# A change to a kernel

A Trainium2 kernel in raw Bass. Each change is traced through the code before it is run; then its result is given, and at the end why.

## The reference

~~~python
import numpy as np
import jax
import jax.numpy as jnp
def _softmax(x, axis=-1):
    return jax.nn.softmax(x, axis=axis)
def _gelu(x):
    return jax.nn.gelu(x, approximate=True)
def _silu(x):
    return jax.nn.silu(x)
def _sigmoid(x):
    return jax.nn.sigmoid(x)
def _layernorm(x, axis=-1, eps=1e-05):
    m = jnp.mean(x, axis=axis, keepdims=True)
    v = jnp.var(x, axis=axis, keepdims=True)
    return (x - m) / jnp.sqrt(v + eps)
def _scatter_add(tgt, idx, src, axis=0):
    return tgt.at[idx].add(src)
def _segment_sum(src, seg, n):
    return jax.ops.segment_sum(src, seg, n)
kernel_name = 'mk_sandwich_d1_jaxref_r4_d1c13b'
def setup_inputs(seed: int=0):
    np.random.seed(seed)
    _w = jnp.asarray
    def _L0_attn_setup():
        import jax, jax.numpy as jnp
        import numpy as np
        EMBED_DIM = 512
        NUM_HEADS = 16
        HEAD_DIM = EMBED_DIM // NUM_HEADS
        WINDOW = 128
        THETA = 10000.0
        def _rope_cos_sin(seq_len, dim, dtype):
            inv_freq = 1.0 / THETA ** (jnp.arange(0, dim, 2, dtype=jnp.float32) / dim)
            t = jnp.arange(seq_len, dtype=jnp.float32)
            angles = t[:, None] * inv_freq[None, :]
            angles = jnp.repeat(angles, 2, axis=-1)
            return (jnp.cos(angles).astype(dtype), jnp.sin(angles).astype(dtype))
        def _rotate_half(x):
            x2 = x.reshape(*x.shape[:-1], x.shape[-1] // 2, 2)
            rot = jnp.stack([-x2[..., 1], x2[..., 0]], axis=-1)
            return rot.reshape(x.shape)
        key = jax.random.key(seed)
        k1, k2, k3, k4 = jax.random.split(key, 4)
        x = jax.random.normal(k1, (2, 512, EMBED_DIM), dtype=jnp.float32)
        scale = 1.0 / np.sqrt(EMBED_DIM)
        W_qkv = jax.random.normal(k2, (EMBED_DIM, 3 * EMBED_DIM), dtype=jnp.float32) * scale
        W_out = jax.random.normal(k3, (EMBED_DIM, EMBED_DIM), dtype=jnp.float32) * scale
        b_out = jax.random.normal(k4, (EMBED_DIM,), dtype=jnp.float32) * 0.01
        return {'x': x, 'W_qkv': W_qkv, 'W_out': W_out, 'b_out': b_out}
    _L0_attn_in = _L0_attn_setup()
    def _L0_ffn_setup():
        import jax, jax.numpy as jnp
        import numpy as np
        D_MODEL = 512
        D_EXPERT = 2048
        EPS = 1e-08
        def ternary_quant(w):
            scale = jnp.mean(jnp.abs(w)) + EPS
            q = jnp.clip(jnp.round(w / scale), -1.0, 1.0) * scale
            return w + jax.lax.stop_gradient(q - w)
        key = jax.random.key(seed)
        k_x, k_up, k_gate, k_down = jax.random.split(key, 4)
        std_in = 1.0 / np.sqrt(D_MODEL)
        std_exp = 1.0 / np.sqrt(D_EXPERT)
        return {'x': jax.random.normal(k_x, (4, 512, D_MODEL), dtype=jnp.float32), 'W_up': jax.random.normal(k_up, (D_EXPERT, D_MODEL), dtype=jnp.float32) * std_in, 'W_gate': jax.random.normal(k_gate, (D_EXPERT, D_MODEL), dtype=jnp.float32) * std_in, 'W_down': jax.random.normal(k_down, (D_MODEL, D_EXPERT), dtype=jnp.float32) * std_exp}
    _L0_ffn_in = _L0_ffn_setup()
    _d = {'L0_attn_x': _L0_attn_in['x'], 'L0_attn_W_qkv': _L0_attn_in['W_qkv'], 'L0_attn_W_out': _L0_attn_in['W_out'], 'L0_attn_b_out': _L0_attn_in['b_out'], 'L0_ffn_W_up': _L0_ffn_in['W_up'], 'L0_ffn_W_gate': _L0_ffn_in['W_gate'], 'L0_ffn_W_down': _L0_ffn_in['W_down']}
    _x0 = _d['L0_attn_x']
    _d['L0_attn_x'] = jax.random.normal(jax.random.fold_in(jax.random.key(seed), 1), (2, 2048, 512), dtype=_x0.dtype)
    del _x0
    return _d
def reference(L0_attn_x, L0_attn_W_qkv, L0_attn_W_out, L0_attn_b_out, L0_ffn_W_up, L0_ffn_W_gate, L0_ffn_W_down):
    def _L0_attn_ref(x, W_qkv, W_out, b_out):
        import jax, jax.numpy as jnp
        import numpy as np
        EMBED_DIM = 512
        NUM_HEADS = 16
        HEAD_DIM = EMBED_DIM // NUM_HEADS
        WINDOW = 128
        THETA = 10000.0
        def _rope_cos_sin(seq_len, dim, dtype):
            inv_freq = 1.0 / THETA ** (jnp.arange(0, dim, 2, dtype=jnp.float32) / dim)
            t = jnp.arange(seq_len, dtype=jnp.float32)
            angles = t[:, None] * inv_freq[None, :]
            angles = jnp.repeat(angles, 2, axis=-1)
            return (jnp.cos(angles).astype(dtype), jnp.sin(angles).astype(dtype))
        def _rotate_half(x):
            x2 = x.reshape(*x.shape[:-1], x.shape[-1] // 2, 2)
            rot = jnp.stack([-x2[..., 1], x2[..., 0]], axis=-1)
            return rot.reshape(x.shape)
        b, l, e = x.shape
        qkv = jnp.einsum('ble,ef->blf', x, W_qkv)
        qkv = qkv.reshape(b, l, NUM_HEADS, HEAD_DIM, 3)
        qkv = jnp.moveaxis(qkv, (4, 2), (0, 2))
        q, k, v = (qkv[0], qkv[1], qkv[2])
        cos, sin = _rope_cos_sin(l, HEAD_DIM, x.dtype)
        q = q * cos + _rotate_half(q) * sin
        k = k * cos + _rotate_half(k) * sin
        i = jnp.arange(l)[:, None]
        j = jnp.arange(l)[None, :]
        mask = (j <= i) & (j >= i - WINDOW)
        scale = 1.0 / np.sqrt(HEAD_DIM)
        scores = jnp.einsum('bhid,bhjd->bhij', q, k) * scale
        scores = jnp.where(mask, scores, jnp.finfo(scores.dtype).min)
        attn = jax.nn.softmax(scores, axis=-1)
        out = jnp.einsum('bhij,bhjd->bhid', attn, v)
        out = jnp.moveaxis(out, 1, 2).reshape(b, l, e)
        return jnp.einsum('ble,ef->blf', out, W_out) + b_out
    def _L0_ffn_ref(x, W_up, W_gate, W_down):
        import jax, jax.numpy as jnp
        import numpy as np
        D_MODEL = 512
        D_EXPERT = 2048
        EPS = 1e-08
        def ternary_quant(w):
            scale = jnp.mean(jnp.abs(w)) + EPS
            q = jnp.clip(jnp.round(w / scale), -1.0, 1.0) * scale
            return w + jax.lax.stop_gradient(q - w)
        wu = ternary_quant(W_up)
        wg = ternary_quant(W_gate)
        wd = ternary_quant(W_down)
        up = jnp.einsum('bsd,ed->bse', x, wu)
        gate = jnp.einsum('bsd,ed->bse', x, wg)
        hidden = jax.nn.silu(up) * gate
        return jnp.einsum('bse,de->bsd', hidden, wd)
    x = L0_attn_x
    x = x + _layernorm(_L0_attn_ref(_layernorm(x, axis=-1), L0_attn_W_qkv, L0_attn_W_out, L0_attn_b_out), axis=-1)
    x = x + _layernorm(_L0_ffn_ref(_layernorm(x, axis=-1), L0_ffn_W_up, L0_ffn_W_gate, L0_ffn_W_down), axis=-1)
    return x
_drawn_inputs = setup_inputs
def setup_inputs(seed=0):
    import zlib
    import numpy as np
    out = dict(_drawn_inputs(seed))
    spreads = {}
    factors = {}
    for name, (base, spread) in spreads.items():
        noise = np.random.default_rng([zlib.crc32(name.encode()), seed]).standard_normal(out[name].shape)
        drawn = base * np.exp(spread * noise) if base else spread * noise
        out[name] = jnp.asarray(drawn.astype(out[name].dtype))
    for name, factor in factors.items():
        out[name] = (out[name] * factor).astype(out[name].dtype)
    return out
~~~

## The kernel

This version passes the check below. Parts that the changes do not touch are left out, as marked.

~~~python
from contextlib import ExitStack
import numpy as np
import concourse.bass as bass
from concourse import mybir
P = 128
F32 = mybir.dt.float32
F16 = mybir.dt.float16
F8 = mybir.dt.float8e4
I32 = mybir.dt.int32
ALU = mybir.AluOpType
ACT = mybir.ActivationFunctionType
AX = mybir.AxisListType
D = 512
H = 16
# ... lines 15 to 18 left out
TOK = BATCH * SEQ
MT = 512
NM = TOK // MT
TT = MT // P
DC = D // P
FC = F // P
NG = H // 4
STEPS = TT * 2
UNITS = NG * STEPS
# ... lines 28 to 33 left out
XN_SCALE = 2.0 ** 10
H_SCALE = 2.0 ** -3
# ... lines 36 to 42 stand in the diff
ALL_PAIRS = HALVES * PAIRS
HELD = 4
DOWN_LAG = 2
FF_FIRST = 58
BY_PE = FF_FIRST
TAIL = ALL_UNITS + LAG + 2
END = FF_FIRST + 2 * (ALL_PAIRS + DOWN_LAG) + 8
# ... lines 50 to 52 left out
PIECES = D * F // P // PIECE
AHEAD = 4
SUM_FIRST = 2
# ... lines 56 to 61 stand in the diff
    [("Q", 2, (2, 3))],
    [("K", 2, (0, 1))],
    [("K", 2, (2, 3))],
    [("V", 1, (0, 1))],
# ... lines 66 to 86 left out
    [("Q", 1, (0, 1))],
    [("Q", 1, (2, 3)), ("K", 1, (0,))],
    [("K", 1, (1, 2, 3))],
    [("OT", 0, ()), ("OT", 1, ())],
# ... lines 91 to 96 stand in the diff
                for u in range(19)] + [
    [("T", 0, ()), ("T", 1, ())],
    [("T", 2, ()), ("T", 3, ())],
    [("Q", 0, (0, 1))],
# ... lines 101 to 114 left out
def tile_of(kind, idx, i):
    if kind == "Y" or (kind, idx) == ("OT", 3):
        return i - 1
    if kind == "T" or kind == "V" and idx == 0 or kind in ("Q", "K") and idx <= 1:
        return i + 1
    return i
def pieces_at(s):
# ... lines 122 to 131 stand in the diff
STARTS = [[] for _ in range(END)]
for _s in range(END):
# ... lines 134 to 139 left out
NUMBER = {job: n for n, job in enumerate(JOBS)}
assert [j for e in ENDS for j in e] == JOBS[len(BEFORE):]
ENDED = {job: s for s, e in enumerate(ENDS) for job in e}
def last_with_three_banks():
    return max(n for n, job in enumerate(JOBS) if job in PREPARED or ENDED[job] <= FF_FIRST - 3)
THREE = last_with_three_banks()
BANK, PRIOR = [], []
# ... lines 147 to 152 stand in the diff
    jobs = []
    q, odd = divmod(s - FF_FIRST, 2)
# ... lines 155 to 168 left out
def at_least(engine, semaphore, value):
    if value > 0:
        engine.wait_ge(semaphore, value)
# ... lines 172 to 175 left out
def layer(nc, x, w_qkv, w_out, b_out, w_up, w_gate, w_down, cos_t, sin_t, bands, ident_in, out):
    with ExitStack() as ctx:
        def sb(name, shape, dt=F32):
            return ctx.enter_context(nc.sbuf_tensor(name, shape, dt))
        def ps(name):
            return ctx.enter_context(nc.psum_tensor(name, [P, 512], F32))
        def sem(name):
            return ctx.enter_context(nc.semaphore(name))
# ... lines 184 to 190 left out
        ident = sb("ident", [P, P])
        minus_half = sb("minus_half", [P, TT])
        bias_bc = sb("bias_bc", [P, D])
        cosT = sb("cosT", [P, MT])
        sinT = sb("sinT", [P, MT])
        band = sb("band", [P, 2 * P])
        band0 = sb("band0", [P, 2 * P])
# ... lines 198 to 204 stand in the diff
        Qp = sb("Qp", [P, 2, 4, MT], F16)
        Kp = sb("Kp", [P, 2, 4, MT], F16)
# ... lines 207 to 216 stand in the diff
        oT = sb("oT", [P, NG, MT])
        y_sb = sb("y_sb", [P, 2, D])
# ... lines 219 to 241 left out
        w_scale, neg_score_scale, o_scale = (sb(n, [P, 1]) for n in ("w_scale", "neg_score_scale", "o_scale"))
# ... lines 243 to 249 left out
        S_ps = [ps("S0"), ps("S1")]
# ... lines 251 to 264 left out
        set_up, wmax_parts_done, wmax_done, wmax_spread, scales = (
            sem("set_up"), sem("wmax_parts_done"), sem("wmax_done"), sem("wmax_spread"), sem("scales"))
        score_done, logit_done, exp_done, pt_done = sem("score_done"), sem("logit_done"), sem("exp_done"), sem("pt_done")
        p_hi_done, p_lo_done, av_done = sem("p_hi_done"), sem("p_lo_done"), sem("av_done")
        o_read, o_inv, o_norm = sem("o_read"), sem("o_inv"), sem("o_norm")
        job_full = sem("job_full")
        cos_done, swap_done, v_hi_done, v_lo_done = (
            sem("cos_done"), sem("swap_done"), sem("v_hi_done"), sem("v_lo_done"))
        xnT_done, oT_done, y_copied = sem("xnT_done"), sem("oT_done"), sem("y_copied")
        sin_done, rot_done, r_hi_done, r_lo_done = sem("sin_done"), sem("rot_done"), sem("r_hi_done"), sem("r_lo_done")
        x_stats, x_mv, x_var, x_rstd, x_shift, xn_done = (
            sem("x_stats"), sem("x_mv"), sem("x_var"), sem("x_rstd"), sem("x_shift"), sem("xn_done"))
        y_stats, y_mv, y_var, y_rstd, y_shift = (
            sem("y_stats"), sem("y_mv"), sem("y_var"), sem("y_rstd"), sem("y_shift"))
        yn_done, x1_done = sem("yn_done"), sem("x1_done")
        f_stats, f_mv, f_var, f_rstd, f_shift, xf_done = (
            sem("f_stats"), sem("f_mv"), sem("f_var"), sem("f_rstd"), sem("f_shift"), sem("xf_done"))
        xs_hi_done, xs_lo_done = sem("xs_hi_done"), sem("xs_lo_done")
        up_done, gate_done, sig_done, su_done, hid_done = (
            sem("up_done"), sem("gate_done"), sem("sig_done"), sem("su_done"), sem("hid_done"))
        h_hi_done, h_lo_done, down_done = sem("h_hi_done"), sem("h_lo_done"), sem("down_done")
        z_copied, z_stats, z_mv, z_var, z_pow, z_rstd, z_shift, z_done, o_done = (
            sem("z_copied"), sem("z_stats"), sem("z_mv"), sem("z_var"), sem("z_pow"), sem("z_rstd"),
            sem("z_shift"), sem("z_done"), sem("o_done"))
# ... lines 289 to 297 stand in the diff
                at_least(engine, swap_done, 2 * (tile * NG + idx) + (1 if kind == "Q" else 2))
            elif kind == "V":
                at_least(engine, v_lo_done, tile * NG + idx + 1)
            elif kind == "OT":
# ... lines 302 to 326 left out
        def weights(n, begin):
# ... lines 328 to 330 left out
            first, at = divmod(begin, cols)
# ... lines 332 to 334 left out
        def load_for_sum(engine, m):
# ... lines 336 to 340 left out
            engine.dma_start(where, weights(n, k * PIECE)).then_inc(sum_loaded[m % 4], 16)
        def cut_chunk(c):
            return cut_raw[cut_home(c // 2)][:, c % 2 * CHUNK:(c % 2 + 1) * CHUNK]
        block = ctx.enter_context(nc.Block())
# ... lines 345 to 351 stand in the diff
                at_least(sp, stored[k], 16 * (tile // 2))
# ... lines 353 to 374 left out
            def turn(U):
                at_least(sp, av_done, U + 1 - TURNED)
                sp.wait_ge(p_lo_done, U + 1)
# ... lines 378 to 383 stand in the diff
                at_least(sp, q_packed, 64 * n)
                sp.dma_start(spill[0].rearrange("s p t -> p s t"), split[:, 0]).then_inc(q_spilled, 16)
            def pack_q(i, g):
                n = i * NG + g
# ... lines 388 to 392 left out
            def spill_k(i, g):
# ... lines 394 to 397 left out
            def pack_k(i, g):
# ... lines 399 to 411 left out
            def load_tables(tile):
                sp.wait_ge(cos_done, 2 * NG * tile)
                sp.wait_ge(sin_done, 2 * NG * tile)
                sp.dma_start(cosT[:], cos_t[tile]).then_inc(table_in, 16)
                sp.dma_start(sinT[:], sin_t[tile]).then_inc(table_in, 16)
            moves = {0: [(spill_k, 1, 0)], 1: [(pack_k, 1, 0)],
                     2: [(carry_k, 0, 0)], 4: [(spill_q, 2, 0)], 5: [(pack_q, 2, 0), (carry_v, 0, 0)],
                     6: [(spill_k, 2, 0)], 8: [(pack_k, 2, 0)],
                     10: [(carry_k, 1, 0)], 13: [(carry_v, 1, 0)],
                     16: [(spill_q, 3, 0)], 17: [(pack_q, 3, 0)], 18: [(spill_k, 3, 0)], 19: [(pack_k, 3, 0)],
                     20: [(carry_k, 2, 0)], 21: [(carry_v, 2, 0)],
# ... lines 423 to 428 stand in the diff
            for part in range(2):
# ... lines 430 to 447 left out
            spill_k(0, 1)
            pack_q(0, 1)
            pack_k(0, 1)
            sp.dma_start(bias_bc[:], b_out.rearrange("(a n) -> a n", a=1).to_broadcast([P, D])).then_inc(bias_in, 16)
# ... lines 452 to 460 stand in the diff
                    load_tables(i + 1)
# ... lines 462 to 483 left out
        def _(pool):
            pool.memset(minus_half[:], -0.5).then_inc(set_up, 1)
# ... lines 486 to 492 left out
            def rstd_of_x(i):
                pool.wait_ge(x_mv, TT * (i + 1))
# ... lines 495 to 501 stand in the diff
            def rstd_of_y(i, t):
                n = i * TT + t + 1
                pool.wait_ge(y_mv, n)
                pool.tensor_scalar(var_y[:, t:t + 1], mv_y[:, t, 1:2], EPS, None, ALU.add).then_inc(y_var, 1)
                pool.tensor_scalar(minus_mean_y[:, t:t + 1], mv_y[:, t, 0:1], -1.0, None, ALU.mult).then_inc(y_var, 1)
                pool.wait_ge(y_var, 2 * n - 1)
                pool.tensor_tensor(rstd_y[:, t:t + 1], var_y[:, t:t + 1], minus_half[:, t:t + 1],
                                   ALU.pow).then_inc(y_rstd, 1)
                pool.wait_ge(y_rstd, n)
                pool.wait_ge(y_var, 2 * n)
                pool.tensor_tensor(shift_y[:, t:t + 1], minus_mean_y[:, t:t + 1], rstd_y[:, t:t + 1],
                                   ALU.mult).then_inc(y_shift, 1)
# ... lines 514 to 545 left out
            def add(i, a, g):
# ... lines 547 to 550 left out
            def layer_norm(i, t):
                pool.wait_ge(x_shift, i + 1)
                pool.tensor_scalar(x_in[:, t, :], x_in[:, t, :], rstd_x[:, t:t + 1], shift_x[:, t:t + 1],
                                   ALU.mult, ALU.add).then_inc(xn_done, 1)
            def y_normalise(n):
                t = n % TT
                pool.wait_ge(y_shift, n + 1)
                pool.tensor_scalar(y_sb[:, n % 2, :], y_sb[:, n % 2, :], rstd_y[:, t:t + 1], shift_y[:, t:t + 1],
                                   ALU.mult, ALU.add).then_inc(yn_done, 1)
            def low(i, a, g):
                n = 2 * (i * NG + g) + a + 1
                pool.wait_ge(r_hi_done, n)
                pool.tensor_tensor(split[:, a, 1], rot[:, a, :], split[:, a, 0], ALU.subtract).then_inc(r_lo_done, 1)
            def normalise(K):
# ... lines 565 to 571 stand in the diff
            def residual(n):
                k = n % (2 * TT)
                pool.wait_ge(x1_loaded[k], 16 * (n // (2 * TT) + 1))
                pool.wait_ge(yn_done, n + 1)
                pool.tensor_tensor(X1[:, k, :], X1[:, k, :], y_sb[:, n % 2, :], ALU.add).then_inc(x1_done, 1)
# ... lines 577 to 599 left out
            for s in range(END):
# ... lines 601 to 606 left out
                for kind, g, tile in ENDS[s]:
                    if kind in ("Q", "K"):
                        times_sin(tile, "QK".index(kind), g)
                        add(tile, "QK".index(kind), g)
                if s % 2 == 0 and 0 <= s - LAG - 1 < ALL_UNITS:
# ... lines 612 to 618 stand in the diff
                        y_normalise(tile * TT + t)
                for kind, t, tile in ENDS[s - 1] if s >= 1 else ():
                    if kind == "Y":
                        rstd_of_y(tile, t)
                for kind, t, tile in ENDS[s - 4] if s >= 4 else ():
                    if kind == "Y":
                        residual(tile * TT + t)
                q = (s - FF_FIRST) // 2 - 1
                if s % 2 == 0 and 0 <= q < ALL_PAIRS - 1:
# ... lines 628 to 634 stand in the diff
                            if half == HALVES - 1:
                                power_of_z(half * HT + t)
# ... lines 637 to 641 left out
        def _(act):
            def empty(job):
                kind, g, tile = job
                number = NUMBER[job]
                bank = J_ps[BANK[number]]
                n = tile * NG + g
                if kind == "V":
                    act.wait_ge(job_full, number + 1)
# ... lines 650 to 652 left out
                    if tile == 0:
                        nc.scalar.activation(Vp[:, g % 2, :, :, 0:HD], src, ACT.Identity,
                                             scale=w_scale[:]).then_inc(v_hi_done, 1)
                    else:
# ... lines 657 to 663 stand in the diff
                    if tile == 0:
                        nc.scalar.activation(xnT[:, :, g * P:(g + 1) * P], src, ACT.Copy).then_inc(xnT_done, 1)
# ... lines 666 to 671 stand in the diff
                n = tile * NG + g
                act.wait_ge(rot_done, 2 * n + a + 1)
                at_least(act, (q_spilled, k_spilled)[a], 16 * n)
                nc.scalar.activation(split[:, a, 0], rot[:, a, :], ACT.Copy).then_inc(r_hi_done, 1)
# ... lines 676 to 683 stand in the diff
                    act.wait_ge(pt_done, U + 1)
                    at_least(act, av_done, U + 1 - TURNED)
                    nc.scalar.activation(turned[:, U % TURNED, 0:4, :].rearrange("p c q -> p (c q)"), PT_ps[U % 2][:],
                                         ACT.Copy, scale=P_SCALE).then_inc(p_hi_done, 1)
                else:
                    act.wait_ge(exp_done, U + 1)
# ... lines 690 to 696 stand in the diff
                nc.scalar.activation(x_in[:, t, :], x_in[:, t, :], ACT.Identity,
                                     bias=shift_x[:, t:t + 1], scale=rstd_x[:, t:t + 1]).then_inc(xn_done, 1)
            def y_normalise(n):
                t = n % TT
                act.wait_ge(y_shift, n + 1)
                nc.scalar.activation(y_sb[:, n % 2, :], y_sb[:, n % 2, :], ACT.Identity,
                                     bias=shift_y[:, t:t + 1], scale=rstd_y[:, t:t + 1]).then_inc(yn_done, 1)
            def ff_layer_norm(n):
# ... lines 705 to 709 left out
                nc.scalar.activation(xf[:], X1[:, n % (2 * TT), :], ACT.Identity,
                                     bias=shift_f[:, t:t + 1], scale=rstd_f[:, t:t + 1]).then_inc(xf_done, 1)
# ... lines 712 to 716 left out
            def gate_curve(q):
                act.wait_ge(up_done, q + 1)
                at_least(act, hid_done, q - 1)
                nc.scalar.activation(sig[:, q % 2, :], FF_ps[FF_BANK[FF_NUMBER[("U", q)]]][:], ACT.Tanh,
                                     scale=sig_scale[:]).then_inc(sig_done, 1)
# ... lines 722 to 730 left out
            def z_normalise(n):
# ... lines 732 to 737 left out
                nc.scalar.activation(y2[:, t, :], src, ACT.Identity,
                                     bias=shift_z[:, t:t + 1], scale=rstd_z[:, t:t + 1]).then_inc(z_done, 1)
            def absolute_sum(m):
                act.wait_ge(sum_loaded[m % 4], 16 * (m // 4 + 1))
                piece = sum_raw[:, m % 4, :]
                nc.scalar.activation(piece, piece, ACT.Abs,
                                     accum_out=partial[:, m // PIECES, m % PIECES:m % PIECES + 1]).then_inc(abs_done, 1)
            def sign(c):
# ... lines 746 to 748 left out
                nc.scalar.activation(flat[n][:, at], cut_chunk(c), ACT.Sign,
                                     bias=minus_rounder[:], saturate=False).then_inc(cut_done, 1)
# ... lines 751 to 766 left out
            for s in range(END):
# ... lines 768 to 774 left out
                for job in ENDS[s - 2] if s >= 2 else ():
                    if job[0] in ("Q", "K"):
# ... lines 777 to 784 stand in the diff
                for m in sums_at(s):
# ... lines 786 to 791 left out
                for half in range(HALVES):
                    first = ff_first_slot(half)
# ... lines 794 to 805 left out
        def _(dve):
# ... lines 807 to 813 left out
            def empty(job):
                kind, g, tile = job
                number = NUMBER[job]
                bank = J_ps[BANK[number]]
# ... lines 818 to 832 left out
                elif kind == "V":
                    dve.wait_ge(v_hi_done, n + 1)
                    src = bank[:].rearrange("p (t h d) -> p t h d", t=TT, h=4)
                    if tile == 0:
                        nc.vector.scalar_tensor_tensor(Vp[:, g % 2, :, :, VALUES:VALUES + HD], src, w_scale[:],
                                                       Vp[:, g % 2, :, :, 0:HD],
                                                       ALU.mult, ALU.subtract).then_inc(v_lo_done, 1)
# ... lines 840 to 842 left out
                elif kind == "Y":
                    m = tile * TT + g
                    if m == 0:
# ... lines 846 to 852 stand in the diff
                at = slice(n, n + 1)
                dve.wait_ge(job_full, number + 1)
                nc.vector.tensor_reduce(total[:, at], bank[:, 0:PIECES], AX.X, ALU.add).then_inc(total_done, 1)
                dve.wait_ge(total_done, n + 1)
                nc.vector.tensor_scalar(w_mean[:, at], total[:, at], 1.0 / (D * F), 1e-8,
                                        ALU.mult, ALU.add).then_inc(mean_done, 1)
                dve.wait_ge(mean_done, n + 1)
                nc.vector.reciprocal(inv_mean[:, at], w_mean[:, at]).then_inc(inverses, 1)
                if n == 2:
                    nc.vector.tensor_scalar(sig_scale[:], w_mean[:, 0:1], 0.5 / XN_SCALE, None, ALU.mult).then_inc(means, 1)
                    nc.vector.tensor_tensor(mean_prod[:, 0:1], w_mean[:, 0:1], w_mean[:, 1:2], ALU.mult).then_inc(means, 1)
                    dve.wait_ge(means, 2)
                    nc.vector.tensor_tensor(mean_prod[:, 1:2], mean_prod[:, 0:1], w_mean[:, 2:3], ALU.mult).then_inc(means, 1)
                    dve.wait_ge(means, 3)
# ... lines 867 to 882 stand in the diff
                if U < BY_PE:
                    nc.vector.scalar_tensor_tensor(turned[:, U % TURNED, 4:8, :].rearrange("p c q -> p (c q)"),
                                                   PT_ps[U % 2][:], P_SCALE,
                                                   turned[:, U % TURNED, 0:4, :].rearrange("p c q -> p (c q)"),
# ... lines 887 to 893 stand in the diff
                dve.wait_ge(av_done, 2 * K + 2)
                at_least(dve, o_norm, K - 1)
                nc.vector.tensor_reduce(
                    o_raw[:, K % 2],
                    O_ps[:, 0:4 * 2 * VALUES].rearrange("p (h s d) -> p h d s", h=4, s=2),
                    AX.X, ALU.add).then_inc(o_read, 1)
                dve.wait_ge(o_read, K + 1)
                nc.vector.reciprocal(rinv[:, K % 2, :], o_raw[:, K % 2, :, HD]).then_inc(o_inv, 1)
            def y_statistics(n):
                t = n % TT
                dve.wait_ge(y_copied, n + 1)
                nc.vector.bn_stats(st_y[:, t, :], y_sb[:, n % 2, :]).then_inc(y_stats, 1)
# ... lines 906 to 1000 left out
            for s in range(END):
# ... lines 1002 to 1004 left out
                for job in ENDS[s]:
# ... lines 1006 to 1011 stand in the diff
                    if 4 <= u < 4 + TT:
# ... lines 1013 to 1015 left out
                for kind, t, tile in ENDS[s - 1] if s >= 1 else ():
                    if kind == "Y":
                        y_statistics(tile * TT + t)
# ... lines 1019 to 1025 stand in the diff
                        if s == first + 2 * (PAIRS + DOWN_LAG) - 2 + t + 1 and half < HALVES - 1:
                            z_statistics(half * HT + t)
                q, odd = divmod(s - FF_FIRST, 2)
# ... lines 1029 to 1041 left out
        def _(pe):
# ... lines 1043 to 1062 left out
            def transpose_probs(U):
                pe.wait_ge(exp_done, U + 1)
# ... lines 1065 to 1071 stand in the diff
                g, t, pair = u // STEPS, u // 2 % TT, u % 2
                if u % STEPS == 0:
                    pe.wait_ge(v_lo_done, i * NG + g + 1)
                if U < BY_PE:
                    pe.wait_ge(p_lo_done, U + 1)
                else:
                    pe.wait_ge(p_turned[U % TURNED], 16 * ((U - BY_PE) // TURNED + 1))
# ... lines 1079 to 1091 left out
            def work(kind, g, tile, chunks):
                dst = J_ps[BANK[NUMBER[(kind, g, tile)]]]
                e = None
                if kind == "V":
# ... lines 1096 to 1102 stand in the diff
                                          W[:, 2, c, g * P:(g + 1) * P], start=(c == 0), stop=(c == DC - 1))
                    return e if TT - 1 in chunks else None
                if kind in ("Q", "K"):
# ... lines 1106 to 1112 stand in the diff
                    return e if DC - 1 in chunks else None
# ... lines 1114 to 1120 stand in the diff
                    return e if NG - 1 in chunks else None
# ... lines 1122 to 1124 left out
                if kind == "OT":
                    pe.wait_ge(o_norm, (tile * NG + g + 1) * TT)
                    src = [o_n[:, g, t].rearrange("p h d -> p (h d)") for t in range(TT)]
                else:
                    pe.wait_ge(xn_done, tile * TT + g + 1)
# ... lines 1130 to 1220 left out
    for first, mask in zip((True, False), masks):
# ... lines 1222 to 1247 left out
~~~

## The check

Each version is built for the chip and then run in the instruction-level simulator with its race detector on. The run must end, and the outputs must be finite and agree with the reference within bounds. A version can fail by a data race, a semaphore race, a deadlock, NaN or inf, wrong values, a read of memory that it has not written, or a refusal by the build. The simulator fills memory that was never written with NaN and refuses most reads of bytes that still belong to an earlier tile.

## Change 1, to the kernel above

~~~diff
--- before.py
+++ after.py
@@ -36,7 +36,7 @@
 NEG = -1.0e38
 LAG = 3
 LEAD = 2
-PROBS, PARTS, TURNED = 4, 2, 4
+PARTS, TURNED = 2, 4
 HT = 2
 HALVES = 2 * NM
 PAIRS = FC // 2
@@ -56,6 +56,9 @@
 CUT_FIRST = 9
 CUT_SLOWLY = 12
 EARLY = 56
+FEWER_PROBS = 60
+T_BY_DMA, OT_BY_DMA = 3, 1
+U16 = mybir.dt.uint16
 ROUNDER = 1.5 * 2.0 ** 23
 FILLER = [
     [("Q", 2, (0, 1))],
@@ -91,6 +94,44 @@
     [("OT", 2, ()), ("V", 0, (0, 1))],
     [("V", 0, (2, 3))],
 ]
+LATER_FILLER = [
+    [("Q", 2, (0, 1))],
+    [("Q", 2, (2, 3))],
+    [("K", 2, (0, 1))],
+    [("K", 2, (2, 3))],
+    [("V", 1, (0, 1))],
+    [("V", 1, (2, 3))],
+    [("Q", 3, (0, 1))],
+    [("Q", 3, (2, 3))],
+    [("Y", 0, (0, 1))],
+    [("Y", 0, (2, 3))],
+    [("Y", 1, (0, 1))],
+    [("Y", 1, (2, 3))],
+    [("K", 3, (0, 1))],
+    [("K", 3, (2, 3))],
+    [("V", 2, (0, 1))],
+    [("V", 2, (2, 3))],
+    [("Y", 2, (0, 1))],
+    [("Y", 2, (2, 3)), ("V", 3, (0,))],
+    [("V", 3, (1, 2, 3))],
+    [("Y", 3, (0, 1))],
+    [("Y", 3, (2, 3))],
+    [("Q", 0, (0, 1, 2))],
+    [("Q", 0, (3,)), ("K", 0, (0, 1))],
+    [("K", 0, (2, 3))],
+    [("Q", 1, (0, 1))],
+    [("Q", 1, (2, 3))],
+    [("K", 1, (0, 1))],
+    [("K", 1, (2, 3))],
+    [("V", 0, (0,))],
+    [("V", 0, (1,))],
+    [("V", 0, (2,))],
+    [("V", 0, (3,))],
+]
+SPLIT_X = [11, 13, 15, 17]
+MERGE_X = [19, 19, 20, 20]
+SPLIT_O = [28, 30, 32, 36]
+MERGE_O = [30, 32, 34, 38]
 FIRST_JOBS = [("Q", 2), ("K", 2), ("V", 1), ("Q", 3), ("K", 3), ("V", 2), ("V", 3)]
 FIRST_CHUNKS = [(kind, idx, c) for kind, idx in FIRST_JOBS for c in range(TT)]
 FIRST_FILLER = [[(kind, idx, (c,)) for n, (kind, idx, c) in enumerate(FIRST_CHUNKS) if n * 2 // 3 == u]
@@ -122,10 +163,22 @@
     i, u = divmod(s, UNITS)
     if i > NM:
         return []
-    table = FILLER if i else FIRST_FILLER
+    table = FIRST_FILLER if i == 0 else FILLER if i == 1 else LATER_FILLER
     pieces = [(kind, idx, tile_of(kind, idx, i), chunks) for kind, idx, chunks in table[u]]
     sums = [("M", SUM_SLOTS[s], 0, ())] if s in SUM_SLOTS else []
+    pieces = [p for p in pieces if not turned_by_dma(p[0], p[2])]
     return sums + [p for p in pieces if 0 <= p[2] < NM and not (i == 0 and (p[2] < 0 or p[:3] in PREPARED))]
+def turned_by_dma(kind, tile):
+    return kind == "T" and tile >= T_BY_DMA or kind == "OT" and tile >= OT_BY_DMA
+def planes_at(s, slots_x, slots_o):
+    i, u = divmod(s, UNITS)
+    x = [("T", t, i + 1) for t in range(TT) if u == slots_x[t]]
+    o = [("OT", g, tile) for tile in range(NM) for g in range(NG) if s == tile * UNITS + slots_o[g]]
+    return [job for job in x + o if job[2] < NM and turned_by_dma(job[0], job[2])]
+def prob_home(U):
+    return U % 4 if U < FEWER_PROBS else U % 3
+def prob_prior(U):
+    return max((V for V in range(max(0, U - 4), U) if prob_home(V) == prob_home(U)), default=None)
 PREPARED = [(kind, idx, 0) for kind, idx in BEFORE]
 JOBS = list(PREPARED)
 ENDS = [[] for _ in range(END)]
@@ -147,6 +200,8 @@
 for _n in range(len(JOBS)):
     BANK.append(_n % 3 if _n <= THREE else [b for b in (0, 1) if b != (BANK[-1] if BANK[-1] < 2 else BANK[-2])][0])
     PRIOR.append(max((m for m in range(_n) if BANK[m] == BANK[_n]), default=None))
+SPLITS = [job for s in range(END) for job in planes_at(s, SPLIT_X, SPLIT_O)]
+SPLIT_NUMBER = {job: n for n, job in enumerate(SPLITS)}
 def ff_first_slot(half):
     return FF_FIRST + 2 * PAIRS * half
 def ff_jobs_at(s):
@@ -198,7 +253,8 @@
         x_in = sb("x_in", [P, TT, D])
         xnT = sb("xnT", [P, DC, MT])
         st_x, mv_x = sb("st_x", [P, TT, 6]), sb("mv_x", [P, TT, 2])
-        var_x, rstd_x, minus_mean_x, shift_x = (sb(n, [P, TT]) for n in ("var_x", "rstd_x", "minus_mean_x", "shift_x"))
+        var_x, rstd_x, minus_mean_x, shift_x, pow_x = (
+            sb(n, [P, TT]) for n in ("var_x", "rstd_x", "minus_mean_x", "shift_x", "pow_x"))
         rot = sb("rot", [P, 2, MT])
         swp = sb("swp", [P, MT])
         split = sb("split", [P, 2, 2, MT], F16)
@@ -207,10 +263,11 @@
         Kc = sb("Kc", [P, H, P], F16)
         Vp = sb("Vp", [P, 2, TT, 4, 2 * VALUES], F16)
         Vc = sb("Vc", [P, H, 2 * VALUES], F16)
-        prob = sb("prob", [P, PROBS, 2, 2 * P])
-        peak = sb("peak", [P, PROBS, 2])
+        prob = sb("prob", [P, 4, 2, 2 * P])
+        peak = sb("peak", [P, 4, 2])
         parts = sb("parts", [P, PARTS, 2, 4 * P], F16)
         turned = sb("turned", [P, TURNED, 8, P], F16)
+        planes = prob[:, 3].rearrange("p h k -> p (h k)")
         o_raw = sb("o_raw", [P, 2, 4, VALUES])
         rinv = sb("rinv", [P, 2, 4])
         o_n = sb("o_n", [P, NG, TT, 4, HD])
@@ -289,9 +346,44 @@
         abs_done, total_done, mean_done, inverses, rounded, cut_done, means = (
             sem("abs_done"), sem("total_done"), sem("mean_done"), sem("inverses"), sem("rounded"),
             sem("cut_done"), sem("means"))
+        split_done, planes_turned, x_merged, x_merged_act, o_merged = (
+            sem("split_done"), sem("planes_turned"), sem("x_merged"), sem("x_merged_act"), sem("o_merged"))
+        x_pow = sem("x_pow")
         tables_scaled, last_lo_done = sem("tables_scaled"), sem("last_lo_done")
         x_rows = x.rearrange("b (n p) d -> p (b n) d", p=P)
         out_rows = out.rearrange("b (n p) d -> p (b n) d", p=P)
+        def words(job):
+            kind, g, tile = job
+            return x_in[:, g, :] if kind == "T" else o_n[:, g].rearrange("p t h d -> p (t h d)")
+        def merged(engine, job):
+            kind, g, tile = job
+            if kind == "OT":
+                engine.wait_ge(o_merged, (tile - OT_BY_DMA) * NG + g + 1)
+            else:
+                engine.wait_ge(x_merged_act if g % 2 else x_merged, (tile - T_BY_DMA) * 2 + g // 2 + 1)
+        def used(engine, job):
+            if turned_by_dma(job[0], job[2]):
+                merged(engine, job)
+            else:
+                engine.wait_ge(job_full, NUMBER[job] + 1)
+        def x_turned(engine, tile):
+            engine.wait_ge(xnT_done, TT * min(tile + 1, T_BY_DMA))
+            if tile >= T_BY_DMA:
+                merged(engine, ("T", 2, tile))
+                merged(engine, ("T", 3, tile))
+        def merge(job):
+            kind, g, tile = job
+            halves = words(job).bitcast(U16).rearrange("p (s c q) -> p c q s", s=2, c=4)
+            if kind == "T":
+                return xnT[:].bitcast(U16).rearrange("p c (t q s) -> p t c q s", t=TT, s=2)[:, g], halves
+            return oT[:, g, :].bitcast(U16).rearrange("p (c q s) -> p c q s", c=4, s=2), halves
+        def may_merge(engine, job):
+            kind, g, tile = job
+            engine.wait_ge(planes_turned, 16 * (SPLIT_NUMBER[job] + 1))
+            if kind == "T":
+                engine.wait_ge(job_full, NUMBER[("V", NG - 1, tile - 1)] + 1)
+            else:
+                engine.wait_ge(job_full, NUMBER[("Y", TT - 1, tile - 1)] + 1)
         def emptied(engine, job):
             kind, idx, tile = job
             if kind in ("Q", "K"):
@@ -345,7 +437,8 @@
         @block.sync
         def _(sp):
             def load_x(tile, t):
-                at_least(sp, job_full, NUMBER[("T", t, tile - 1)] + 1 if tile else 0)
+                if tile:
+                    used(sp, ("T", t, tile - 1))
                 sp.dma_start(x_in[:, t, :], x_rows[:, tile * TT + t, :]).then_inc(x_loaded[t], 16)
             def load_x1(tile, t):
                 k = tile % 2 * TT + t
@@ -378,6 +471,10 @@
                 sp.dma_start_transpose(out=turned[:, U % TURNED],
                                        in_=parts[:, U % PARTS].rearrange("p s k -> p (s k)")
                                        ).then_inc(p_turned[U % TURNED], 16)
+            def turn_planes(job):
+                sp.wait_ge(split_done, SPLIT_NUMBER[job] + 1)
+                sp.dma_start_transpose(out=words(job).bitcast(F16).rearrange("p (b q) -> p b q", q=P),
+                                       in_=planes.bitcast(F16)).then_inc(planes_turned, 16)
             def spill_q(i, g):
                 n = i * NG + g
                 sp.wait_ge(r_lo_done, 2 * n + 1)
@@ -423,6 +520,9 @@
                      24: [(spill_q, 0, 1)], 25: [(spill_k, 0, 1), (pack_q, 0, 1)], 26: [(pack_k, 0, 1)],
                      27: [(carry_k, 3, 0)], 29: [(carry_v, 3, 0)],
                      30: [(spill_q, 1, 1)], 31: [(pack_q, 1, 1)]}
+            later = {16: [], 10: [(spill_q, 3, 0)], 15: [(pack_q, 3, 0)], 17: [(spill_k, 3, 0)], 18: [(pack_k, 3, 0)],
+                     19: [], 30: [(spill_q, 1, 1)]}
+            later[10] += moves[10]
             for t in range(TT):
                 load_x(0, t)
             sp.dma_start(ident[:], ident_in).then_inc(ident_loaded, 16)
@@ -452,9 +552,11 @@
             sp.dma_start(Wo[:], w_out.rearrange("(c p) n -> p c n", p=P)).then_inc(wo_in, 16)
             for s in range(END):
                 i, u = divmod(s, UNITS)
+                for job in planes_at(s - 1, SPLIT_X, SPLIT_O):
+                    turn_planes(job)
                 if BY_PE <= s < ALL_UNITS:
                     turn(s)
-                for move, g, ahead in moves.get(u, ()):
+                for move, g, ahead in later[u] if i >= 2 and u in later else moves.get(u, ()):
                     if i + ahead < NM and s >= 2:
                         move(i + ahead, g)
                 if u == 19 and i + 1 < NM:
@@ -495,7 +597,13 @@
                 pool.tensor_scalar(var_x[:], mv_x[:, :, 1], EPS, None, ALU.add).then_inc(x_var, 1)
                 pool.tensor_scalar(minus_mean_x[:], mv_x[:, :, 0], -1.0, None, ALU.mult).then_inc(x_var, 1)
                 pool.wait_ge(x_var, 2 * i + 1)
-                pool.tensor_tensor(rstd_x[:], var_x[:], minus_half[:], ALU.pow).then_inc(x_rstd, 1)
+                if i < T_BY_DMA:
+                    pool.tensor_tensor(rstd_x[:], var_x[:], minus_half[:], ALU.pow).then_inc(x_rstd, 1)
+                else:
+                    pool.wait_ge(scales, 7)
+                    pool.tensor_tensor(pow_x[:], var_x[:], minus_half[:], ALU.pow).then_inc(x_pow, 1)
+                    pool.wait_ge(x_pow, i - T_BY_DMA + 1)
+                    pool.tensor_scalar(rstd_x[:], pow_x[:], w_scale[:], None, ALU.mult).then_inc(x_rstd, 1)
                 pool.wait_ge(x_rstd, i + 1)
                 pool.wait_ge(x_var, 2 * i + 2)
                 pool.tensor_tensor(shift_x[:], minus_mean_x[:], rstd_x[:], ALU.mult).then_inc(x_shift, 1)
@@ -565,7 +673,7 @@
                 i, k = divmod(K, UNITS // 2)
                 g, t = divmod(k, TT)
                 if t == 0 and i:
-                    pool.wait_ge(job_full, NUMBER[("OT", g, i - 1)] + 1)
+                    used(pool, ("OT", g, i - 1))
                 pool.wait_ge(o_inv, K + 1)
                 pool.tensor_tensor(o_n[:, g, t, :, :], o_raw[:, K % 2, :, 0:HD],
                                    rinv[:, K % 2, :].unsqueeze(2).to_broadcast([P, 4, HD]), ALU.mult).then_inc(o_norm, 1)
@@ -612,7 +720,7 @@
                     normalise((s - LAG - 1) // 2)
                 if u == 9 and i + 1 < NM:
                     rstd_of_x(i + 1)
-                if 11 <= u < 11 + TT and s < EARLY:
+                if 11 <= u < 11 + TT and s < EARLY and i + 1 < NM:
                     layer_norm(i + 1, u - 11)
                 for kind, t, tile in ENDS[s - 3] if 3 <= s else ():
                     if kind == "Y" and s - 3 < EARLY:
@@ -628,7 +736,7 @@
                     hidden_low(q)
                 for half in range(HALVES):
                     first = ff_first_slot(half)
-                    if s == first - 10:
+                    if s == first - 9:
                         rstd_of_half(half)
                     for t in range(HT):
                         if s == first + 2 * (PAIRS + DOWN_LAG) - 2 + t + 2:
@@ -657,7 +765,7 @@
                         nc.scalar.activation(Vp[:, g % 2, :, :, 0:HD], src, ACT.Copy).then_inc(v_hi_done, 1)
                 elif kind == "OT":
                     act.wait_ge(job_full, number + 1)
-                    nc.scalar.activation(oT[:, g, :], bank[:], ACT.Identity, scale=o_scale[:]).then_inc(oT_done, 1)
+                    nc.scalar.activation(oT[:, g, :], bank[:], ACT.Copy).then_inc(oT_done, 1)
                 elif kind == "T":
                     act.wait_ge(job_full, number + 1)
                     src = bank[:].rearrange("p (c q) -> p c q", c=DC)
@@ -666,6 +774,24 @@
                     else:
                         nc.scalar.activation(xnT[:, :, g * P:(g + 1) * P], src, ACT.Identity,
                                              scale=w_scale[:]).then_inc(xnT_done, 1)
+            def split_words(job):
+                kind, g, tile = job
+                number = SPLIT_NUMBER[job]
+                if kind == "T":
+                    act.wait_ge(xn_done, tile * TT + g + 1)
+                else:
+                    act.wait_ge(o_norm, (tile * NG + g + 1) * TT)
+                if number:
+                    act.wait_ge(planes_turned, 16 * number)
+                else:
+                    act.wait_ge(p_lo_done, FEWER_PROBS)
+                nc.scalar.activation(planes.bitcast(U16).rearrange("p (s n) -> p s n", s=2),
+                                     words(job).bitcast(U16).rearrange("p (n s) -> p s n", s=2),
+                                     ACT.Copy).then_inc(split_done, 1)
+            def merge_words(job):
+                may_merge(act, job)
+                out, halves = merge(job)
+                nc.scalar.activation(out, halves, ACT.Copy).then_inc(x_merged_act, 1)
             def rotated_high(job):
                 kind, g, tile = job
                 a = "QK".index(kind)
@@ -676,8 +802,8 @@
             def exp(U):
                 act.wait_ge(logit_done, U + 1)
                 for a in range(2):
-                    e = nc.scalar.activation(prob[:, U % PROBS, a, :], prob[:, U % PROBS, a, :], ACT.Exp,
-                                             bias=peak[:, U % PROBS, a:a + 1], scale=-1.0)
+                    e = nc.scalar.activation(prob[:, prob_home(U), a, :], prob[:, prob_home(U), a, :], ACT.Exp,
+                                             bias=peak[:, prob_home(U), a:a + 1], scale=-1.0)
                 e.then_inc(exp_done, 1)
             def p_high(U):
                 if U < BY_PE:
@@ -690,7 +816,7 @@
                     k = U - PARTS
                     if k >= BY_PE:
                         act.wait_ge(p_turned[k % TURNED], 16 * ((k - BY_PE) // TURNED + 1))
-                    nc.scalar.activation(parts[:, U % PARTS, 0, :], prob[:, U % PROBS].rearrange("p h k -> p (h k)"),
+                    nc.scalar.activation(parts[:, U % PARTS, 0, :], prob[:, prob_home(U)].rearrange("p h k -> p (h k)"),
                                          ACT.Copy, scale=P_SCALE).then_inc(p_hi_done, 1)
             def layer_norm(i, t):
                 act.wait_ge(x_shift, i + 1)
@@ -777,8 +903,13 @@
                         rotated_high(job)
                 if s == 0:
                     rotated_high(("K", 1, 0))
-                if 11 <= u < 11 + TT and i + 1 < NM and s >= EARLY:
-                    layer_norm(i + 1, u - 11)
+                if 10 <= u < 10 + TT and i + 1 < NM and s >= EARLY:
+                    layer_norm(i + 1, u - 10)
+                for job in planes_at(s, SPLIT_X, SPLIT_O):
+                    split_words(job)
+                for job in planes_at(s, MERGE_X, MERGE_O):
+                    if job[0] == "T" and job[1] % 2:
+                        merge_words(job)
                 for kind, t, tile in ENDS[s - 3] if s >= 3 else ():
                     if kind == "Y" and s - 3 >= EARLY:
                         y_normalise(tile * TT + t)
@@ -846,7 +977,8 @@
                         dve.wait_ge(bias_in, 16)
                     dve.wait_ge(job_full, number + 1)
                     at_least(dve, x1_done, m - 1)
-                    nc.vector.tensor_tensor(y_sb[:, m % 2, :], bank[:], bias_bc[:], ALU.add).then_inc(y_copied, 1)
+                    nc.vector.scalar_tensor_tensor(y_sb[:, m % 2, :], bank[:], o_scale[:], bias_bc[:],
+                                                   ALU.mult, ALU.add).then_inc(y_copied, 1)
                 elif kind == "M":
                     mean_of(g, number, bank)
             def mean_of(n, number, bank):
@@ -867,16 +999,21 @@
                     nc.vector.tensor_scalar(y_scale[:], mean_prod[:, 1:2], 1.0 / H_SCALE, None, ALU.mult).then_inc(means, 1)
                     dve.wait_ge(means, 4)
                     nc.vector.tensor_tensor(y_scale_sq[:], y_scale[:], y_scale[:], ALU.mult).then_inc(means, 1)
+            def merge_words(job):
+                may_merge(dve, job)
+                out, halves = merge(job)
+                nc.vector.tensor_copy(out, halves).then_inc(x_merged if job[0] == "T" else o_merged, 1)
             def logits(U):
                 i, u = divmod(U, UNITS)
                 mask = band0 if u // 2 % TT == 0 and i % PER_BATCH == 0 else band
                 dve.wait_ge(score_done, U + 1)
-                at_least(dve, p_lo_done, U + 1 - PROBS)
+                if prob_prior(U) is not None:
+                    dve.wait_ge(p_lo_done, prob_prior(U) + 1)
                 for a in range(2):
                     e = nc.vector.tensor_tensor_reduce(
-                        out=prob[:, U % PROBS, a, :], in0=S_ps[U % 2][:, a * 2 * P:(a + 1) * 2 * P],
+                        out=prob[:, prob_home(U), a, :], in0=S_ps[U % 2][:, a * 2 * P:(a + 1) * 2 * P],
                         in1=mask[:], scale=neg_score_scale[:], scalar=3.0e38,
-                        op0=ALU.add, op1=ALU.min, accum_out=peak[:, U % PROBS, a:a + 1])
+                        op0=ALU.add, op1=ALU.min, accum_out=peak[:, prob_home(U), a:a + 1])
                 e.then_inc(logit_done, 1)
             def p_low(U):
                 dve.wait_ge(p_hi_done, U + 1)
@@ -887,7 +1024,7 @@
                                                    ALU.mult, ALU.subtract).then_inc(p_lo_done, 1)
                 else:
                     nc.vector.scalar_tensor_tensor(parts[:, U % PARTS, 1, :],
-                                                   prob[:, U % PROBS].rearrange("p h k -> p (h k)"),
+                                                   prob[:, prob_home(U)].rearrange("p h k -> p (h k)"),
                                                    P_SCALE, parts[:, U % PARTS, 0, :],
                                                    ALU.mult, ALU.subtract).then_inc(p_lo_done, 1)
             def sum_halves(K):
@@ -1006,6 +1143,9 @@
                     empty(job)
                 for U in high_units(s):
                     p_low(U)
+                for job in planes_at(s, MERGE_X, MERGE_O):
+                    if job[0] == "OT" or job[1] % 2 == 0:
+                        merge_words(job)
                 if s % 2 == 0 and 0 <= s - LAG - 1 < ALL_UNITS:
                     sum_halves((s - LAG - 1) // 2)
                 if i + 1 < NM:
@@ -1019,7 +1159,7 @@
                 for half in range(HALVES):
                     first = ff_first_slot(half)
                     for t in range(HT):
-                        if s == first - 13 + t:
+                        if s == first - 13 + 3 * t:
                             ff_statistics(half * HT + t)
                         if s == first - 8 + 4 * t:
                             ff_low(half * HT + t)
@@ -1065,7 +1205,7 @@
                 at_least(pe, p_lo_done, U - 1)
                 for a in range(4):
                     e = pe.transpose(PT_ps[U % 2][:, a * P:(a + 1) * P],
-                                     prob[:, U % PROBS, a // 2, (a % 2) * P:(a % 2 + 1) * P], ident[:])
+                                     prob[:, prob_home(U), a // 2, (a % 2) * P:(a % 2 + 1) * P], ident[:])
                 e.then_inc(pt_done, 1)
             def weighted_values(U):
                 i, u = divmod(U, UNITS)
@@ -1096,7 +1236,7 @@
                     if 0 in chunks:
                         pe.wait_ge(wv_in[0], 16)
                         pe.wait_ge(wv_in[1], 16)
-                        pe.wait_ge(xnT_done, TT * (tile + 1))
+                        x_turned(pe, tile)
                     for t in chunks:
                         for c in range(DC):
                             e = pe.matmul(dst[:, t * P:(t + 1) * P], xnT[:, c, t * P:(t + 1) * P],
@@ -1106,7 +1246,7 @@
                     part = "QK".index(kind)
                     if 0 in chunks:
                         pe.wait_ge(w_in[part], 16)
-                        pe.wait_ge(xnT_done, TT * (tile + 1))
+                        x_turned(pe, tile)
                     for c in chunks:
                         e = pe.matmul(dst[:], W[:, part, c, g * P:(g + 1) * P], xnT[:, c, :],
                                       start=(c == 0), stop=(c == DC - 1))
@@ -1114,7 +1254,9 @@
                 if kind == "Y":
                     if 0 in chunks:
                         pe.wait_ge(wo_in, 16)
-                        pe.wait_ge(oT_done, NG * (tile + 1))
+                        pe.wait_ge(oT_done, NG)
+                        if tile >= OT_BY_DMA:
+                            merged(pe, ("OT", NG - 1, tile))
                     for c in chunks:
                         e = pe.matmul(dst[:], oT[:, c, g * P:(g + 1) * P], Wo[:, c, :],
                                       start=(c == 0), stop=(c == NG - 1))
~~~

### Trace

1. The diff, in order.
- Constants: `PROBS` goes; `FEWER_PROBS`, `T_BY_DMA = 3`, `OT_BY_DMA = 1`, `U16`, `LATER_FILLER` and slot lists arrive.
- `pieces_at` picks a table and drops T and OT jobs done by DMA. `planes_at`, `prob_home`, `prob_prior`, `SPLITS` are new.
- SBUF: `pow_x` is added; `planes` aliases `prob[:, 3]`. Six semaphores are added.
- Helpers: `words`, `merged`, `used`, `x_turned`, `merge`, `may_merge`.
- SP: `load_x` waits through `used`; `turn_planes`; some moves shift for i >= 2.
- Pool: `rstd_x` takes `w_scale` from tile 3; `normalise` waits through `used`; `rstd_of_half` is one slot later.
- ACT: OT copy loses `o_scale`; split and merge are added; layer norm is one slot earlier.
- DVE: Y applies `o_scale`; merges; `logits` waits by `prob_prior`; second `ff_statistics` is two slots later.
- PE: `prob_home`, `x_turned`, `merged`.

2. Sizes: UNITS is 4 * 8 = 32 and NM is 4096 / 512 = 8. `LATER_FILLER` has 32 rows, with Q, K, V and Y each covering chunks 0 to 3 for every index. For i = 8 only Y of tile 7 survives. The i = 1 table keeps T of tile 2 and OT 3 of tile 0; OT of tile 1 is filtered. Tile 3's T falls in i = 2 and goes by DMA. No job is lost or doubled.

3. Does `planes` overlap live probabilities? Slot 3 is last used by U = 59. The first split is OT 0 of tile 1 at s = 32 + 28 = 60, with `act.wait_ge(p_lo_done, FEWER_PROBS)`. `p_low(59)` reads `prob` after `p_hi_done` 60, so that count covers both readers. Later units use slots 0 to 2. The alias is closed by that wait.

4. Does the 4-to-3 change reuse a slot early? U = 60 takes slot 0, prior 56, wait 57. U = 61 takes slot 1, prior 57. U = 62 takes slot 2, prior 58. U = 63 takes slot 0; among 59 to 62 the match is 60, wait 61. U = 255 takes slot 0, prior 252. For U below 58 `p_low` follows the PE transposes. The number of slots by which `logits` leads `p_low` lies in left-out lines; SP's `turn(s)` at slot s suggests `p_low(s)` there, leaving three slots enough with `LEAD = 2`.

5. Is `planes` overwritten while the DMA reads it? Split n waits `planes_turned` at 16 * n; transpose n waits `split_done` n + 1. So only one is in flight and each multiple of 16 is a full completion. The Trainium skill's DMA page warns about two transposes in flight from different streams; here all printed ones are issued by `sp`, a single stream.

6. Is the bit layout right? The split writes low halves to columns 0..511 and high halves to 512..1023 as uint16. Both engines compute in fp32, and the Vector page says integers below 2^24 are exact, so 65535 survives. The transpose takes [128, 1024] to [128, 8, 128], the same shapes as `parts` to `turned`. Block s * 4 + c, partition p, column q holds half s of source row q, feature c * 128 + p. `merge` reads `(s c q)` and writes `(t q s)`, placing the word at `xnT[p, c, t * 128 + q]`. For OT, c is the token tile and p is (h d), so `oT[p, g, c * 128 + q]` is correct. DMA bytes typed F16 can spell NaN bit patterns, but no arithmetic engine reads them as F16; the readers use U16. Whether the DMA model complains of such patterns is not settled by any page; the Trainium skill does not say.

7. Is `xnT` overwritten too soon? Tile 3 merges at i = 2, u = 19 and 20. `may_merge` waits for V 3 of tile 2, at u = 17 and 18. Q 2, K 2, Q 3, K 3, V 1 and V 2 precede it, so V 3 is the last reader. The next reader, Q 0 of tile 3 at u = 21, calls `x_turned`: DVE counts g = 0, 2 and ACT counts g = 1, 3, each (tile - 3) * 2 + 2. T of tile 7 waits 10 on each, which five tiles supply.

8. Is `oT` or `o_n` overwritten too soon? Merge of tile 1, g = 0, waits Y 3 of tile 0. OT 3 of tile 1 merges at s = 70; Y of tile 1 starts at s = 72 and waits `o_merged` 4. `normalise` for g = 3 of tile i runs at s = 32i + 28 through 32i + 34; the split is at 32i + 36 and waits `o_norm`. The next tile's normalise waits `used`. The last OT split is s = 260, within END = 326.

9. Is `x_in` safe? ACT layer norm of tile i + 1 runs at u = 10..13, ahead of splits at 11, 13, 15, 17; `xn_done` is waited. `turn_planes` writes the same bytes only after `split_done`, and `load_x` waits `merged`, so its DMA follows the merging read.

10. Are the scales right? From tile 3 `rstd_x` is pow times `w_scale`, and `shift_x` uses that product, so the whole row is scaled once; tiles 1 and 2 still scale in ACT. `wait_ge(scales, 7)` covers the read. `x_pow` counts 1 to 5. For Y, `bank * o_scale + bias` is equal to scaling `oT` first, in all tiles. DVE's own wait on `o_scale` is in left-out lines; Y is late, and its inputs pass through ACT after the scale set-up.

11. Can the queues lock? At slot 19 DVE and ACT await PE's slot 18 and SP's slot 18. SP slot 18 opens with the T 3 transpose, and its slot 17 `spill_k(3)` needs K 3, ended at u = 13. `pack_q(3)` at 15 follows the last score of g = 1, near slot 13. `later` drops no pack or spill: Q 3 and K 3 move from 16..19 to 10, 15, 17, 18, and carry at 10 is kept. For half 2, first = 90: Y 0 ends s = 73, residual 77, stats 77; Y 1 ends 75, residual 79, stats 80; `rstd_of_half` is at 81, before `ff_low` at 82. ACT's slot for `ff_layer_norm` is left out; an early one could block, but nothing printed shows that. The load slots of `x` are also left out.

12. Operands: merges are SBUF to SBUF with three free dimensions; `pool` touches no PSUM; `o_scale` is a [P, 1] pointer. The one new SBUF tensor, `pow_x`, holds 16 bytes a partition.

13. Forecast: no printed line yields a fault. The riskiest new access is the `planes` alias, closed by `act.wait_ge(p_lo_done, FEWER_PROBS)` and then `planes_turned`. The remaining doubts are a slot cycle in left-out lines and the F16 view of raw halves. A pass is expected.

Verdict before the run: it passes the check (chance of passing: 69 in 100).

### Result

The version produced NaN or inf.

~~~text
NonfiniteError: prob has 2037 nan elements, 1.554107666015625%
~~~

## Trying a fix

Step 6 left open whether F16 halves trip the check. They do: 2037 of the 131072 elements of `planes.bitcast(F16)`, a view of `prob[:, 3]`, are 1.554107666015625%, near the 3.1% expected of its 65536 low halves. `turn_planes` must name both sides U16, which has no NaN and keeps all the bits.

~~~diff
--- before.py
+++ after.py
@@ -474,6 +474,6 @@
             def turn_planes(job):
                 sp.wait_ge(split_done, SPLIT_NUMBER[job] + 1)
-                sp.dma_start_transpose(out=words(job).bitcast(F16).rearrange("p (b q) -> p b q", q=P),
-                                       in_=planes.bitcast(F16)).then_inc(planes_turned, 16)
+                sp.dma_start_transpose(out=words(job).bitcast(U16).rearrange("p (b q) -> p b q", q=P),
+                                       in_=planes.bitcast(U16)).then_inc(planes_turned, 16)
             def spill_q(i, g):
                 n = i * NG + g
~~~

Every 16-bit pattern is a finite integer as U16, so neither side of the transpose can hold NaN, and element size, shapes, bytes and semaphore counts stay as they were. `split_words` and `merge` already use U16 on the same bytes. The main risk is that the build takes only F16 or bf16 in a DMA transpose. The stop at a transpose may also have hidden a later race or lock. Chance of passing: 82 in 100.

The patched version passed the check.

The run confirms that the stop came from the F16 naming and that no second fault hid behind it in the simulator; the patched version was not run on a chip. The patch only quiets the check, moves the same bytes and gives up nothing. In the try, "near the 3.1%" compares unlike shares: 1.554% is of all 131072 elements, and 2037 / 65536 is 3.11%. For "must name both sides", the output side was not tested alone.

## Why change 1 failed

The rule follows from the count and from the repair that passed: the simulator judges the finiteness of an operand that a DMA reads in the dtype of the view through which it is read, even though the DMA only moves bytes. Before the change the printed transposes in `turn` read `parts`, which holds real F16 values, so the declared dtype was the true one.

On a chip (not run) the DMA page describes the transpose as reordering 2-byte elements, with casts only on the GpSimd path, so only the checker appears to object; the page's transpose constraints list bf16 and fp16 as dtypes.

The trace in hindsight. Step 6 reached the exact place and left it: "DMA bytes typed F16 can spell NaN bit patterns, but no arithmetic engine reads them as F16". It leaned on the idea that only arithmetic reads are judged, then called the matter unsettled, and step 13 counted it as a remaining doubt while forecasting a pass.

The printed check has NaN among its failures. Counting patterns would have shown that the doubt was not a rare event. Five set exponent bits occur in about 1 of 32 nearly uniform low halves, and all but about 2 of those 2048 are NaN rather than infinity, in each of the 28 OT and 20 T splits. With such numbers, meeting the check was all but certain if operands are judged by dtype. The change's own code also treats the same bytes as `U16` in `split_words` and `merge`; the patched version makes the two operands of `turn_planes` agree with them.

One slip stands in step 11: the merges at slot 19 are of T 0 and T 1, whose transposes SP issues at its slots 12 and 14, and the T 3 transpose of SP slot 18 is first awaited by a merge at slot 20. That only loosens the wait and hides no fault.

To carry over. When a change moves raw halves of float32 words through a DMA, check the dtype of the view through which each operand is read: the simulator counts NaN patterns in a float view even if nothing computes with it, and random low halves seen as fp16 give about 1 in 32.
